# A change to a kernel

A Trainium2 kernel in Tile for eight cores. Each change is traced through the code before it is run; then its result is given, and at the end why.

## The inputs

From the reference program:

~~~python
kernel_name = 'mk_adaln_d1_jaxref_r8_c9245c'
~~~

The reference program's inputs, by name, type and shape, before any split over the cores:

~~~text
L0_attn_x: bfloat16 [4, 256, 256]
L0_attn_Wq: bfloat16 [256, 256]
L0_attn_bq: bfloat16 [256]
L0_attn_Wk: bfloat16 [256, 256]
L0_attn_bk: bfloat16 [256]
L0_attn_Wv: bfloat16 [256, 256]
L0_attn_bv: bfloat16 [256]
L0_attn_Wo: bfloat16 [256, 256]
L0_attn_bo: bfloat16 [256]
L0_ffn_router_weight: bfloat16 [64, 256]
L0_ffn_gate_up_proj: bfloat16 [64, 256, 192]
L0_ffn_down_proj: bfloat16 [64, 96, 256]
L0_c: bfloat16 [4, 256]
L0_wmod: bfloat16 [256, 1536]
~~~

## The kernel

This version passes the check below.

~~~python
import numpy as np
import ml_dtypes
import concourse.bass as bass
import concourse.tile as tile
from concourse import mybir
from concourse.libnrt import PhysicalAddress, get_dma_mask_from_physical, logical_to_physical_core_id
BF = mybir.dt.bfloat16
F32 = mybir.dt.float32
ACT = mybir.ActivationFunctionType
ALU = mybir.AluOpType
AX = mybir.AxisListType
ET = mybir.EngineType
GROUP = [list(range(8))]
def input_shard_spec():
    return {
        "L0_attn_x": (("core_a", "core_b"), None, None),
        "L0_c": (("core_a", "core_b"), None),
    }
def _tables():
    bf = ml_dtypes.bfloat16
    i = np.arange(128)
    ident = np.eye(128)
    tri = np.where(i[None, :] <= i[:, None], 0.0, -1e30)
    ltri = (i[:, None] < i[None, :]).astype(np.float64)
    blk = np.zeros((128, 128))
    blk[i, i // 16] = 1.0
    blk[i, 24 + i // 16] = 1.0
    cst = np.concatenate([tri, tri.T, ltri, -ident, blk, i[:, None] <= i[None, :]], axis=1)
    inv = 1.0 / 10000.0 ** (np.arange(8, dtype=np.float32) / np.float32(8))
    fr = np.arange(256, dtype=np.float32)[:, None] * inv[None, :]
    d = np.arange(128) % 16
    sgn = np.where(np.arange(128) % 2 == 0, -1.0, 1.0)[:, None]
    cos = np.cos(fr)[:, d // 2].T * 0.5
    sin = np.sin(fr)[:, d // 2].T * 0.5 * sgn
    par = (np.arange(128) // 16) % 2
    trig = np.zeros((2, 128, 1024))
    for hf in range(2):
        ca, sa = cos[:, hf * 128:hf * 128 + 128], sin[:, hf * 128:hf * 128 + 128]
        ms = [(par == e)[:, None] for e in range(2)]
        trig[hf] = np.concatenate([ca, cos[:, 0:128], sa, sin[:, 0:128]] + [t_ * m for m in ms for t_ in (ca, sa)], axis=1)
    core = np.zeros((8, 128, 16), np.float32)
    for p in range(8):
        core[p, :, 0] = 0.0 if p % 2 else -1e30
        core[p, :, 1:9] = (np.arange(8) < p)[None, :]
        core[p, :, 9] = p % 2
    return ident.astype(bf), cst.astype(bf), trig.astype(bf), core
def kernel(tc: tile.TileContext, ins: dict, outs: list) -> None:
    nc = tc.nc
    x, c = ins["L0_attn_x"], ins["L0_c"]
    wmod = ins["L0_wmod"]
    out = outs[0]
    id_np, cst_np, trig_np, core_np = _tables()
    id_d = nc.inline_tensor(id_np, name="k_id")
    cst_d = nc.inline_tensor(cst_np, name="k_cst")
    trig_d = nc.inline_tensor(trig_np, name="k_trig")
    core_d = nc.inline_tensor(core_np, name="k_core")
    V, A, P, G, SP = nc.vector, nc.scalar, nc.tensor, nc.gpsimd, nc.sync
    with tc.sbuf_pool(name="sb", bufs=1) as sb, tc.psum_pool(name="ps", bufs=6) as pp, tc.psum_pool(name="p1", bufs=1) as p1, \
            tc.sbuf_pool(name="wk", bufs=3) as wk, \
            tc.manual_schedule(engines={ET.PE, ET.Activation, ET.DVE, ET.Pool, ET.SP}):
        def bank(shape, dt=F32, name="pb"):
            return pp.tile(shape, dt, name=name, tag="bank")
        def S(shape, dt, name):
            return sb.tile(shape, dt, name=name)
        xb = S([128, 2, 256], BF, "xb")
        ident_t = S([128, 128], BF, "ident")
        ident = ident_t[:]
        crow = S([1, 256], BF, "crow")
        wnat = {nm: S([128, 2, 256], BF, "n" + nm) for nm in ("Wq", "Wk", "Wv", "Wo")}
        wm = S([128, 2, 1536], BF, "wm")
        cst = S([128, 6, 128], BF, "cst")
        trig = S([128, 1024], BF, "trig")
        trigk = trig[:, 0:512].rearrange("p (r t) -> p r t", r=2)
        trigq = trig[:, 512:1024].rearrange("p (s r t) -> p s r t", s=2, r=2)
        core = S([128, 16], F32, "core")
        rnat = S([64, 256], BF, "rnat")
        brow = S([2, 256], BF, "brow")
        bro2 = S([2, 256], BF, "bro2")
        brw2 = S([2, 256], BF, "brw2")
        def wsrc(nm):
            return ins["L0_attn_" + nm][:, :].rearrange("(k p) f -> p k f", p=128)
        zt = S([128, 512], BF, "zt")
        V.memset(zt[:], 0.0)
        ones = S([128, 128], BF, "ones")
        V.memset(ones[:], 1.0)
        mhalf = S([128, 1], F32, "mhalf")
        G.memset(mhalf[:], -0.5)
        warm = S([1, 1], F32, "warm")
        A.dma_start(out=crow[:], in_=c[:, :])
        A.dma_start(out=ident, in_=id_d[:, :])
        A.activation(warm[:], zt[0:1, 0:1], ACT.Tanh)
        A.dma_start(out=brow[0:1, :], in_=ins["L0_attn_bk"][:].unsqueeze(0))
        A.dma_start(out=brow[1:2, :], in_=ins["L0_attn_bq"][:].unsqueeze(0))
        SP.dma_start(out=xb[:, 0, :], in_=x[0, 0:128, :])
        SP.dma_start(out=xb[:, 1, :], in_=x[0, 128:256, :])
        SP.dma_start(out=wnat["Wq"][:], in_=wsrc("Wq"))
        SP.dma_start(out=wm[:, :, 0:512], in_=wmod[:, 0:512].rearrange("(k p) f -> p k f", p=128))
        G.dma_start(out=wnat["Wk"][:], in_=wsrc("Wk"))
        G.dma_start(out=bro2[0:1, :], in_=ins["L0_attn_bv"][:].unsqueeze(0))
        vpid = V.partition_id()
        xown = xb[:, bass.ds(vpid % 2, 1), :].squeeze(1)
        pid = SP.partition_id()
        SP.dma_start(out=trig[:], in_=trig_d[bass.ds(pid % 2, 1), :, :].squeeze(0))
        SP.dma_start(out=cst[:], in_=cst_d[:, :].rearrange("p (a b) -> p a b", a=6))
        SP.dma_start(out=wnat["Wv"][:], in_=wsrc("Wv"))
        SP.dma_start(out=core[:], in_=core_d[bass.ds(pid, 1), :, :].squeeze(0))
        SP.dma_start(out=wm[:, :, 512:1536], in_=wmod[:, 512:1536].rearrange("(k p) f -> p k f", p=128))
        SP.dma_start(out=wnat["Wo"][:], in_=wsrc("Wo"))
        SP.dma_start(out=rnat[:], in_=ins["L0_ffn_router_weight"][:, :])
        fy = p1.tile([128, 512], F32, name="fy", tag="y")
        def filler(n, fb=fy):
            for _ in range(n):
                P.matmul(fb[:], zt[:, 0:128], zt[:], start=True, stop=True)
        gu_d = ins["L0_ffn_gate_up_proj"]
        dn_d = ins["L0_ffn_down_proj"]
        NL = 8
        eg = 64 // NL
        gu = [S([128, eg, 2, 2, 96], BF, f"gu{g}") for g in range(NL)]
        dn = S([128, 48, 256], BF, "dn")
        dv = dn_d.rearrange("e i h -> (e i) h").rearrange("(j p) h -> p j h", p=128)
        def load_gu(eng, g):
            eng.dma_start(out=gu[g][:].rearrange("p e k w i -> p e (k w i)"), in_=gu_d[g * eg:(g + 1) * eg, :, :].rearrange("e (p k) f -> p e (k f)", k=2))
        for g in range(NL - 1):
            load_gu(SP, g)
        def load_dn(eng, a, b):
            eng.dma_start(out=dn[:, a:b, :], in_=dv[:, a:b, :])
        load_dn(SP, 24, 30)
        tri, triT, ltri, nident, blk, keep = (cst[:, i, :] for i in range(6))
        xh = S([128, 2, 256], BF, "xh")
        st = S([128, 3, 6], F32, "st")
        mv = S([128, 3, 2], F32, "mv")
        rs = S([128, 3], F32, "rs")
        ve = S([128, 3], F32, "ve")
        def stats(i, src):
            V.bn_stats(st[:, i, :], src)
            V.bn_aggr(mv[:, i, :], st[:, i, :])
            V.tensor_scalar(ve[:, i:i + 1], mv[:, i, 1:2], 1e-5, None, ALU.add)
            G.tensor_tensor(rs[:, i:i + 1], ve[:, i:i + 1], mhalf[:], ALU.pow)
        filler(5)
        stats(1, xb[:, 0, :])
        cps = bank([128, 2], F32, "cps")
        for k in range(2):
            P.matmul(cps[:, k:k + 1], crow[0:1, k * 128:(k + 1) * 128], ones[0:1, 0:1], start=True, stop=True)
        filler(2)
        cth = S([128, 2], F32, "cth")
        A.activation(cth[:], cps[:], ACT.Tanh, scale=0.5)
        cs2 = S([128, 2], F32, "cs2")
        csf = S([128, 2], F32, "csf")
        csb = S([128, 2, 2], BF, "csb")
        stats(0, xown)
        V.scalar_tensor_tensor(cs2[:], cth[:], 1.0, cps[:], ALU.add, ALU.mult)
        V.tensor_scalar(csb[:, :, 0], cs2[:], 0.5, None, ALU.mult)
        G.tensor_scalar(csf[:], cs2[:], 0.5, None, ALU.mult)
        G.tensor_tensor(csb[:, :, 1], csf[:], csb[:, :, 0], ALU.subtract)
        V.tensor_scalar(xh[:, 1, :], xb[:, 0, :], mv[:, 1, 0:1], rs[:, 1:2], ALU.subtract, ALU.mult)
        V.tensor_scalar(xh[:, 0, :], xown, mv[:, 0, 0:1], rs[:, 0:1], ALU.subtract, ALU.mult)
        b2 = brow[:].rearrange("r (a two) -> r a two", two=2)
        s2 = brw2[:].rearrange("r (a two) -> r a two", two=2)
        G.tensor_copy(s2[:, :, 0], b2[:, :, 1])
        G.tensor_copy(s2[:, :, 1], b2[:, :, 0])
        G.dma_start(out=bro2[1:2, :], in_=ins["L0_attn_bo"][:].unsqueeze(0))
        wT = {nm: S([128, 2, 256], BF, "T" + nm) for nm in ("Wk", "Wq")}
        wR = {nm: S([128, 2, 256], BF, "R" + nm) for nm in ("Wk", "Wq")}
        def wtr(nm):
            ps = bank([128, 2, 256], BF, "t" + nm)
            for o in range(2):
                for k in range(2):
                    P.transpose(ps[:, k, o * 128:(o + 1) * 128], wnat[nm][:, o, k * 128:(k + 1) * 128], ident)
            A.copy(wT[nm][:], ps[:])
            pv = ps[:].rearrange("p k (a two) -> p (k a) two", two=2)
            rv = wR[nm][:].rearrange("p k (a two) -> p (k a) two", two=2)
            A.copy(rv[:, :, 0], pv[:, :, 1])
            A.copy(rv[:, :, 1], pv[:, :, 0])
        mps = p1.tile([128, 12], F32, name="mps", tag="o")
        modc = S([128, 12], F32, "modc")
        def mod_mm(j, base, step, parts=1, dst=mps):
            n = 2 * parts
            for i in range(n):
                k, q = divmod(i, parts)
                P.matmul(dst[:, j:j + 1], wm[:, k, base:base + 127 * step + 1:step], csb[:, k, q:q + 1], start=(i == 0), stop=(i == n - 1))
        wtr("Wk")
        wtr("Wq")
        hps = bank([128, 2, 2, 128], BF, "hps")
        hT = S([128, 2, 2, 128], BF, "hT")
        for b in (1, 0):
            for k in range(2):
                P.transpose(hps[:, k, b, :], xh[:, b, k * 128:(k + 1) * 128], ident)
        for j in range(4):
            mod_mm(j, j * 128, 1)
        V.tensor_copy(modc[:, 0:2], mps[:, 0:2])
        V.tensor_scalar(modc[:, 2:4], mps[:, 2:4], 1.0, None, ALU.add)
        for k in range(2):
            V.tensor_scalar(hT[:, k], hps[:, k], modc[:, 2 + k:3 + k], modc[:, k:k + 1], ALU.mult, ALU.add)
        bps = bank([128, 2, 4], BF, "bps")
        for k in range(2):
            P.transpose(bps[:, k, 0:2], brow[:, k * 128:(k + 1) * 128], ident[0:2, 0:2])
            P.transpose(bps[:, k, 2:4], brw2[:, k * 128:(k + 1) * 128], ident[0:2, 0:2])
        bcol = S([128, 2, 4], F32, "bcol")
        V.tensor_copy(bcol[:], bps[:])
        qx = S([128, 2, 2, 128], BF, "qx")
        kT = S([128, 2, 2, 128], BF, "kT")
        def qk_mm(t):
            os = slice(t * 128, t * 128 + 128)
            kps = bank([128, 2, 256], F32, f"kps{t}")
            qps = bank([128, 2, 128], F32, f"qps{t}")
            for k in range(2):
                for r, w_ in enumerate((wT, wR)):
                    P.matmul(kps[:, r, :], w_["Wk"][:, k, os], hT[:, k].rearrange("p b t -> p (b t)"), start=(k == 0 and r == 0), stop=(k == 1), skip_group_check=True)
            for r, w_ in enumerate((wT, wR)):
                for k in range(2):
                    P.matmul(qps[:, r, :], w_["Wq"][:, k, os], hT[:, k, 0, :], start=(k == 0), stop=(k == 1))
            return kps, qps
        def qk_rope(t, kps, qps):
            qb = wk.tile([128, 2, 128], BF, name=f"qb{t}", tag="qb")
            kt = wk.tile([128, 2, 256], BF, name=f"kt{t}", tag="kt")
            if t == 0:
                for r in range(2):
                    V.scalar_tensor_tensor(kt[:, r, :], kps[:, r, :], bcol[:, t, 2 * r:2 * r + 1], trigk[:, r, :], ALU.add, ALU.mult)
            else:
                kb = wk.tile([128, 2, 256], BF, name=f"kb{t}", tag="kb")
                for r in range(2):
                    A.activation(kb[:, r, :], kps[:, r, :], ACT.Identity, bias=bcol[:, t, 2 * r:2 * r + 1])
                V.tensor_tensor(kt[:], kb[:], trigk, ALU.mult)
            for r in range(2):
                A.activation(qb[:, r, :], qps[:, r, :], ACT.Identity, bias=bcol[:, t, 2 * r + 1:2 * r + 2])
            V.tensor_tensor(kT[:, t].rearrange("p b t -> p (b t)"), kt[:, 0, :], kt[:, 1, :], ALU.add)
            qt = wk.tile([128, 2, 2, 128], BF, name=f"qt{t}", tag="qt")
            V.tensor_tensor(qt[:], qb[:].unsqueeze(1).broadcast_to([128, 2, 2, 128]), trigq, ALU.mult)
            V.tensor_tensor(qx[:, t], qt[:, :, 0, :], qt[:, :, 1, :], ALU.add)
        kq0 = qk_mm(0)
        kq1 = qk_mm(1)
        qk_rope(0, *kq0)
        qk_rope(1, *kq1)
        psv = bank([128, 2, 256], BF, "wtv")
        for o in range(2):
            for k in range(2):
                P.transpose(psv[:, k, o * 128:(o + 1) * 128], wnat["Wv"][:, o, k * 128:(k + 1) * 128], ident)
        wvT = S([128, 2, 256], BF, "wvT")
        A.copy(wvT[:], psv[:])
        filler(5)
        woS = S([128, 2, 256], BF, "woS")
        dgs = S([128, 4, 128], BF, "dgs")
        vx = S([128, 2, 16, 17], BF, "vx")
        G.memset(vx[:, 0, :, 16:17], 1.0)
        G.tensor_copy(vx[:, 1, :, 16], core[:, 9:10].broadcast_to([128, 16]))
        def v_mm(b):
            for k in range(2):
                P.matmul(vps[:, b, :], hT[:, k, b, :], wvT[:, k, :], start=(k == 0), stop=(k == 1))
        m4 = S([128, 2, 2, 2, 2, 2], F32, "m4")
        def pass1(t, pr):
            sps = [bank([128, 2, 2, 128], F32, f"sp{t}{pr}{r}") for r in range(2)]
            for s in range(2):
                for r in range(2):
                    rg = 2 * pr + r
                    rows = slice(32 * rg, 32 * rg + 32)
                    P.matmul(sps[r][:, s].rearrange("p b t -> p (b t)"), qx[rows, t, s, :], kT[rows, t].rearrange("p b t -> p (b t)"), start=(s == 0), stop=False, tile_position=(32 * rg, 0), skip_group_check=True)
            for r in range(2):
                P.matmul(sps[r][:, :, 0, :], ident, tri.unsqueeze(1).broadcast_to([128, 2, 128]), start=False, stop=True, skip_group_check=True)
            for r in range(2):
                V.tensor_reduce(m4[:, t, pr, r], sps[r][:], AX.X, ALU.max)
        mpad = [S([128, 128], BF, f"mpad{t}") for t in range(2)]
        mT = [S([128, 128], BF, f"mT{t}") for t in range(2)]
        for t in range(2):
            G.memset(mpad[t][:], 0.0)
        def mmax(t):
            mv_ = m4[:, t].rearrange("p a r s b -> p (a r) s b")
            mp4 = mpad[t][:].rearrange("p (r j) -> p r j", r=4)
            V.scalar_tensor_tensor(mp4[:, :, 0:2], mv_[:, :, :, 1], core[:, 0:1], mv_[:, :, :, 0], ALU.add, ALU.max)
            V.tensor_scalar(mp4[:, :, 2:4], mp4[:, :, 0:2], core[:, 0:1], None, ALU.subtract)
        def mtr(t):
            mtp = bank([128, 128], BF, f"mtp{t}")
            P.transpose(mtp[:], mpad[t][:], ident)
            V.tensor_copy(mT[t][:], mtp[:])
        pT = S([128, 2, 4, 2, 2, 128], BF, "pT")
        def pass2(t, pr):
            sps = [bank([128, 2, 2, 128], F32, f"st{t}{pr}{r}") for r in range(2)]
            for b in range(2):
                for s in range(2):
                    for r in range(2):
                        rg = 2 * pr + r
                        rows = slice(32 * rg, 32 * rg + 32)
                        P.matmul(sps[r][:, b, s, :], kT[rows, t, b, :], qx[rows, t, s, :], start=(b == 0 and s == 0), stop=False, tile_position=(32 * rg, 0), skip_group_check=True)
            for b in range(2):
                for s in range(2):
                    for r in range(2):
                        rg = 2 * pr + r
                        rows = slice(32 * rg, 32 * rg + 32)
                        col = 32 * rg + 2 * b + s
                        P.matmul(sps[r][:, b, s, :], nident[rows, col:col + 1].broadcast_to([32, 128]), mT[t][rows, :], start=False, stop=False, tile_position=(32 * rg, 0), skip_group_check=True)
            for r in range(2):
                rg = 2 * pr + r
                P.matmul(sps[r][:, 0], ident, triT.unsqueeze(1).broadcast_to([128, 2, 128]), start=False, stop=True, skip_group_check=True)
                A.activation(pT[:, t, rg].rearrange("p b s q -> p (b s q)"), sps[r][:].rearrange("p b s q -> p (b s q)"), ACT.Exp)
        def direct(t, pr, masked):
            sps = [bank([128, 2, 2, 128], F32, f"sd{t}{pr}{r}") for r in range(2)]
            for b in range(2):
                for s in range(2):
                    for r in range(2):
                        rg = 2 * pr + r
                        rows = slice(32 * rg, 32 * rg + 32)
                        P.matmul(sps[r][:, b, s, :], kT[rows, t, b, :], qx[rows, t, s, :], start=(b == 0 and s == 0), stop=not masked, tile_position=(32 * rg, 0), skip_group_check=True)
            for r in range(2):
                rg = 2 * pr + r
                if masked:
                    P.matmul(sps[r][:, 0], ident, triT.unsqueeze(1).broadcast_to([128, 2, 128]), start=False, stop=True, skip_group_check=True)
                A.activation(pT[:, t, rg].rearrange("p b s q -> p (b s q)"), sps[r][:].rearrange("p b s q -> p (b s q)"), ACT.Exp)
        def mask(t, pr, eng=V):
            pv = pT[:, t, 2 * pr:2 * pr + 2, 0]
            eng.tensor_tensor(pv, pv, keep.unsqueeze(1).unsqueeze(1).broadcast_to([128, 2, 2, 128]), ALU.mult)
        sq = S([128, 2, 4, 128], BF, "sq")
        mx2 = S([16, 2], F32, "mx2")
        okt = S([16, 1], BF, "okt")
        oki = S([1, 1], mybir.dt.int32, "oki")
        ops_ = []
        rec = S([128, 16], F32, "rec")
        ob = S([128, 16, 16], BF, "ob")
        oT = S([128, 2, 128], BF, "oT")
        def av_mm(t):
            ops_.append(p1.tile([128, 8, 17], F32, name="ops0", tag="o") if t == 0 else bank([128, 8, 17], F32, "ops1"))
            for rg in range(4):
                for s in range(2):
                    h = t * 8 + rg * 2 + s
                    for b in range(2):
                        P.matmul(ops_[t][:, h - 8 * t, :], pT[:, t, rg, b, s, :], vx[:, b, h, :], start=(b == 0), stop=(b == 1))
        def av_rec(t):
            hs = slice(8 * t, 8 * t + 8)
            V.reciprocal(rec[:, hs], ops_[t][:, :, 16])
        def av_norm(t):
            hs = slice(8 * t, 8 * t + 8)
            V.tensor_tensor(ob[:, hs, :], ops_[t][:, :, 0:16], rec[:, hs].unsqueeze(2).broadcast_to([128, 8, 16]), ALU.mult)
        def av_flip(t):
            otp = bank([128, 128], BF, f"otp{t}")
            P.transpose(otp[:], ob[:, 8 * t:8 * t + 8, :].rearrange("p h d -> p (h d)"), ident)
            V.tensor_copy(oT[:, t, :], otp[:])
        for t, eng in ((0, G), (1, V)):
            eng.tensor_tensor(sq[:, t, 2:4, :], kT[:, t], kT[:, t], ALU.mult)
            eng.tensor_tensor(sq[:, t, 0:2, :], qx[:, t], qx[:, t], ALU.mult)
        direct(0, 0, False)
        direct(0, 1, False)
        for j in range(4):
            mod_mm(4 + j, (512 if j < 2 else 1280) + (j % 2) * 128, 1, parts=2)
        filler(1)
        sg4 = S([128, 4], F32, "sg4")
        ab4 = S([128, 4], F32, "ab4")
        gcol = S([128, 4], F32, "gcol")
        xo = S([128, 256], BF, "xo")
        V.tensor_copy(xo[:], xown)
        V.tensor_scalar(sg4[:], mps[:, 4:8], 0.0, -0.5, ALU.is_ge, ALU.add)
        V.scalar_tensor_tensor(ab4[:], sg4[:], 4.0, mps[:, 4:8], ALU.mult, ALU.mult)
        V.scalar_tensor_tensor(gcol[:], ab4[:], 0.5, sg4[:], ALU.max, ALU.mult)
        nb = bank([16, 3, 128], F32, "nb")
        for t in range(2):
            for i in range(2):
                P.matmul(nb[:, 0, :], blk[:, 16 * t:16 * t + 16], sq[:, t, i, :], start=(t == 0 and i == 0), stop=(t == 1), skip_group_check=True)
            P.matmul(nb[:, 1:3, :], blk[:, 16 * t:16 * t + 16], sq[:, t, 2:4, :], start=False, stop=(t == 1), skip_group_check=True)
        V.tensor_reduce(mx2[:, 0:1], nb[:, 0, :], AX.X, ALU.max)
        V.tensor_reduce(mx2[:, 1:2], nb[:, 1:3, :], AX.XY, ALU.max)
        V.tensor_scalar(okt[:], mx2[:, 0:1], mx2[:, 1:2], 6400.0, ALU.mult, ALU.is_le)
        direct(1, 0, False)
        vps = bank([128, 2, 256], F32, "vps")
        v_mm(0)
        v_mm(1)
        direct(1, 1, True)
        okp = bank([1, 2], F32, "okp")
        P.matmul(okp[:, 0:1], ones[0:16, 0:1], okt[:], start=True, stop=True)
        filler(2)
        mask(0, 0)
        mask(0, 1)
        V.tensor_copy(vx[:, 0, :, 0:16], vps[:, 0].rearrange("p (h d) -> p h d", h=16))
        V.tensor_copy(oki[:], okp[:, 0:1])
        V.tensor_scalar(vx[:, 1, :, 0:16], vps[:, 1].rearrange("p (h d) -> p h d", h=16), core[:, 9:10], None, ALU.mult)
        for o in range(2):
            G.tensor_scalar(woS[:, o, :], wnat["Wo"][:, o, :], gcol[:, o:o + 1], None, ALU.mult)
        mask(1, 0, G)
        for o in range(4):
            G.tensor_scalar(dgs[:, o, :], ident, gcol[:, o:o + 1], None, ALU.mult)
        identf = S([128, 128], F32, "identf")
        G.tensor_copy(identf[:], ident)
        corb = S([1, 8], BF, "corb")
        G.tensor_copy(corb[:], core[0:1, 1:9])
        fin = S([128, 8, 256], BF, "fin")
        engs = (ET.PE, ET.Activation, ET.DVE)
        nok = nc.values_load(oki[0:1, 0:1], engines=engs)
        with tc.If(nok != 16, preferred_fallthrough_block=False):
            for t in range(2):
                for pr in range(2):
                    pass1(t, pr)
                mmax(t)
                mtr(t)
                for pr in range(2):
                    pass2(t, pr)
        aps = p1.tile([128, 256], F32, name="aps", tag="y")
        P.matmul(aps[:], ident, xo[:], start=True, stop=False, skip_group_check=True)
        av_mm(0)
        av_rec(0)
        av_norm(0)
        wops = bank([128, 2, 256], BF, "wops")
        for o in range(2):
            for k in range(2):
                P.transpose(wops[:, k, o * 128:(o + 1) * 128], woS[:, o, k * 128:(k + 1) * 128], ident)
        bps2 = bank([128, 2, 2], BF, "bps2")
        for k in range(2):
            P.transpose(bps2[:, k, :], bro2[:, k * 128:(k + 1) * 128], ident[0:2, 0:2])
        woT = S([128, 2, 256], BF, "woT")
        A.copy(woT[:], wops[:])
        bcb = S([128, 2, 2], BF, "bcb")
        A.copy(bcb[:], bps2[:])
        av_mm(1)
        av_rec(1)
        av_norm(1)
        av_flip(0)
        rps = bank([128, 2, 64], BF, "rps")
        for k in range(2):
            P.transpose(rps[:, k, :], rnat[:, k:k + 255:2], ident[0:64, 0:64])
        av_flip(1)
        for k in range(2):
            P.matmul(aps[:], bcb[:, k, 0:1].broadcast_to([128, 128]), woT[:, k, :], start=False, stop=False, skip_group_check=True)
        for o in range(2):
            P.matmul(aps[:, o * 128:(o + 1) * 128], bcb[:, o, 1:2].broadcast_to([128, 128]), dgs[:, o, :], start=False, stop=False, skip_group_check=True)
        P.matmul(aps[:], oT[:, 0, :], woT[:, 0, :], start=False, stop=False, skip_group_check=True)
        P.matmul(aps[:], oT[:, 1, :], woT[:, 1, :], start=False, stop=True, skip_group_check=True)
        A.activation(warm[:], zt[0:1, 0:1], ACT.Silu)
        x1 = S([128, 256], F32, "x1")
        fb = bank([128, 512], F32, "fill")
        filler(3, fb)
        gbp = bank([128, 256], F32, "gbp")
        for o in range(2):
            P.matmul(gbp[:, o * 128:(o + 1) * 128], ones[:], dgs[:, 2 + o, :], start=True, stop=True)
        mps2 = bank([128, 4], F32, "mps2")
        for j in range(4):
            mod_mm(j, (768 if j < 2 else 1024) + (j % 2), 2, dst=mps2)
        rwT = S([128, 2, 64], F32, "rwT")
        gb = S([128, 256], F32, "gb")
        A.copy(modc[:, 8:10], mps2[:, 0:2])
        A.activation(modc[:, 10:12], mps2[:, 2:4], ACT.Copy, bias=1.0)
        A.copy(rwT[:], rps[:])
        A.copy(gb[:], gbp[:])
        stats(2, aps[:])
        xc = S([128, 256], F32, "xc")
        V.tensor_scalar(xc[:], aps[:], mv[:, 2, 0:1], None, ALU.subtract)
        A.copy(x1[:], aps[:])
        dr = S([128, 128], F32, "dr")
        V.tensor_scalar(dr[:], identf[:], rs[:, 2:3], None, ALU.mult)
        h2ps = [bank([128, 128], F32, f"h2ps{k}") for k in range(2)]
        h2b = S([128, 2, 128], BF, "h2b")
        h2f = S([128, 2, 128], F32, "h2f")
        for k in range(2):
            P.matmul(h2ps[k][:], xc[:, k:k + 255:2], dr[:], start=True, stop=True)
        for k in range(2):
            V.tensor_scalar(h2b[:, k, :], h2ps[k][:], modc[:, 10 + k:11 + k], modc[:, 8 + k:9 + k], ALU.mult, ALU.add)
        for k in (1, 0):
            A.activation(h2f[:, k, :], h2ps[k][:], ACT.Identity, scale=modc[:, 10 + k:11 + k], bias=modc[:, 8 + k:9 + k])
        hU = S([128, 64, 96], BF, "hU")
        hW = S([128, 64, 96], BF, "hW")
        hWT = S([128, 48, 128], BF, "hWT")
        wtb = S([128, 64], F32, "wtb")
        yps = ypb = None
        def gate_up(g, fuse=False):
            gp = bank([128, 4, 96], F32, f"gp{g}")
            up = bank([128, 4, 96], F32, f"up{g}")
            gt, el = divmod(4 * g, eg)
            for k in range(2):
                for w, dst in enumerate((gp, up)):
                    P.matmul(dst[:], h2b[:, k, :], gu[gt][:, el:el + 4, k, w, :], start=(k == 0), stop=(k == 1))
            sg = wk.tile([128, 4, 96], BF, name=f"sg{g}", tag="sg")
            A.activation(sg[:], gp[:], ACT.Silu)
            if fuse:
                for e in range(4):
                    V.scalar_tensor_tensor(hW[:, 4 * g + e, :], sg[:, e, :], wtb[:, 4 * g + e:4 * g + e + 1], up[:, e, :], ALU.mult, ALU.mult)
            else:
                V.tensor_tensor(hU[:, 4 * g:4 * g + 4, :], sg[:], up[:], ALU.mult)
        def weigh(g):
            es = slice(4 * g, 4 * g + 4)
            V.tensor_tensor(hW[:, es, :], hU[:, es, :], wtb[:, es].unsqueeze(2).broadcast_to([128, 4, 96]), ALU.mult)
        def flip(g):
            pt = bank([128, 3, 128], BF, f"pt{g}")
            flat = hW[:, 4 * g:4 * g + 4, :].rearrange("p e i -> p (e i)")
            for j in range(3):
                P.transpose(pt[:, j, :], flat[:, j * 128:(j + 1) * 128], ident)
            A.copy(hWT[:, 3 * g:3 * g + 3, :], pt[:])
        LAST = (12, 13, 14)
        def down(g):
            for j in range(3 * g, 3 * g + 3):
                if g in LAST:
                    P.matmul(ypb[:], hWT[:, j, :], dns[:, j - 36, :], start=(j == 36), stop=(j == 44))
                else:
                    P.matmul(yps[:], hWT[:, j, :], dn[:, j, :], start=(j == 24), stop=(j == 23))
        lg = S([128, 64], F32, "lg")
        m8 = S([128, 8], F32, "m8")
        lg2 = S([128, 64], F32, "lg2")
        msk = S([128, 64], BF, "msk")
        nmx = S([128, 1], F32, "nmx")
        cnt = S([1, 64], BF, "cnt")
        call = S([1, 8, 64], BF, "call")
        th = S([128, 64], F32, "th")
        om = S([128, 64], F32, "om")
        em = S([128, 64], F32, "em")
        den = S([128, 1], F32, "den")
        gate_up(0)
        gate_up(1)
        lps = p1.tile([128, 64], F32, name="lps", tag="o")
        for k in range(2):
            P.matmul(lps[:], h2f[:, k, :], rwT[:, k, :], start=(k == 0), stop=(k == 1))
        V.tensor_copy(lg[:], lps[:])
        V.max(m8[:], lg[:])
        gate_up(2)
        V.match_replace(lg2[:], m8[:], lg[:], -3e38)
        V.tensor_scalar(nmx[:], m8[:, 0:1], -0.5, None, ALU.mult)
        V.tensor_tensor(msk[:], lg2[:], lg[:], ALU.is_lt)
        gate_up(3)
        A.activation(th[:], lg[:], ACT.Tanh, bias=nmx[:], scale=0.5)
        gate_up(4)
        cps2 = p1.tile([1, 64], F32, name="cps2", tag="o")
        P.matmul(cps2[:], ones[:, 0:1], msk[:], start=True, stop=True)
        V.tensor_copy(cnt[:], cps2[:])
        with tc.collective(replica_groups=GROUP, shared_outs=[call[:]], sems=1) as cc:
            (recv,) = cc.sems
            inc = cc.remote_dma_broadcast_einops(call[:], cnt[:], remote_sem=recv, repeat="R p f -> S p R f")
            V.tensor_copy(gu[NL - 1][0:1, 0, 0, 0, 0:1], cnt[:, 0:1])
            load_gu(SP, NL - 1)
            for a, b in ((36, 48), (30, 36), (0, 12), (12, 24)):
                load_dn(SP, a, b)
            cc.wait_inc(recv, inc, acquire=[call[:]])
        G.memset(fin[:], 0.0)
        dns = S([128, 9, 256], BF, "dns")
        for j in range(9):
            G.tensor_tensor(dns[:, j, :], dn[:, 36 + j, :], gb[:], ALU.mult)
        V.tensor_scalar(om[:], th[:], -1.0, 1.0, ALU.mult, ALU.add)
        gate_up(5)
        V.reciprocal(om[:], om[:])
        gate_up(6)
        V.scalar_tensor_tensor(em[:], th[:], 1.0, om[:], ALU.add, ALU.mult)
        gate_up(7)
        V.scalar_tensor_tensor(em[:], em[:], 1.0, msk[:], ALU.mult, ALU.mult, accum_out=den[:])
        gate_up(8)
        V.reciprocal(den[:], den[:])
        gate_up(9)
        V.tensor_scalar(em[:], em[:], den[:], None, ALU.mult)
        pps = p1.tile([128, 64], F32, name="pps", tag="o")
        P.matmul(pps[:], ltri, msk[:], start=True, stop=False)
        for r in range(8):
            P.matmul(pps[:], corb[0:1, r:r + 1].broadcast_to([1, 128]), call[0:1, r, :], start=False, stop=(r == 7))
        V.scalar_tensor_tensor(wtb[:], pps[:], 127.5, em[:], ALU.is_lt, ALU.mult)
        yps = p1.tile([128, 256], F32, name="yps", tag="y")
        ypb = p1.tile([128, 256], F32, name="ypb", tag="o")
        weigh(8)
        gate_up(10, True)
        flip(8)
        weigh(9)
        gate_up(11, True)
        flip(9)
        gate_up(12, True)
        flip(10)
        weigh(0)
        gate_up(13, True)
        flip(11)
        weigh(1)
        gate_up(14, True)
        flip(12)
        gate_up(15, True)
        ahead = [2, 3, 4, 5, 6, 7]
        flips = [13, 14, 15, 0, 1, 2, 3, 4, 5, 6, 7]
        downs = [8, 9, 10, 11, 15, 0, 1, 2, 3, 4, 5, 6, 7]
        flip(flips.pop(0))
        while flips:
            if ahead:
                weigh(ahead.pop(0))
            flip(flips.pop(0))
            down(downs.pop(0))
        for g in downs + list(LAST):
            down(g)
        z = S([128, 256], F32, "z")
        V.tensor_tensor(z[:], yps[:], gb[:], ALU.mult)
        V.tensor_tensor(z[:], z[:], x1[:], ALU.add)
        x2 = S([128, 256], BF, "x2")
        V.tensor_tensor(x2[:], ypb[:], z[:], ALU.add)
        ov = out.rearrange("b (s t) f -> t (b s) f", s=2)
        SP.dma_start(out=ov[:, 0, :], in_=x2[:])
        with tc.collective(replica_groups=GROUP, shared_outs=[fin[:]], sems=1) as cc:
            (recv,) = cc.sems
            for arm in tc.SwitchCoreId([ET.Pool]):
                rank = arm.logical % 8
                node4 = arm.node_id_4
                root = logical_to_physical_core_id(arm.logical - rank, node4, trn_type="TRN2")
                pa = PhysicalAddress.from_phys(root)
                mask = get_dma_mask_from_physical(arm.pa.phys, root)
                if rank:
                    cc.remote_dma(fin[:, rank, :], x2[:], remote_sem=recv, pid=pa.pnc, routing_id=pa.rid, dma_engine_mask=mask)
                else:
                    cc.wait_entry_barrier(synchronizes=[fin[:]])
                    total = 0
                    for r in range(1, 8):
                        src = logical_to_physical_core_id(arm.logical + r, node4, trn_type="TRN2")
                        total += bin(get_dma_mask_from_physical(src, root)).count("1")
                    cc.wait_inc(recv, total, acquire=[fin[:]])
        SP.dma_start(out=ov[:, 1:4, :], in_=fin[:, 1:4, :])
        A.dma_start(out=ov[:, 4:8, :], in_=fin[:, 4:8, :])
~~~

## The check

Each version is built for the chip and then run in the instruction-level simulator with its race detector on. The run must end, and the outputs must be finite and agree with the reference within bounds. A version can fail by a data race, a semaphore race, a deadlock, NaN or inf, wrong values, a read of memory that it has not written, or a refusal by the build. The simulator fills memory that was never written with NaN and refuses most reads of bytes that still belong to an earlier tile. Tile gives a tile its slot at its first write; tiles of one tag take their slots in the order in which the code first writes them, while other ready work may be reordered; a deadlock over slots is found when the kernel is built.

## Change 1, to the kernel above

~~~diff
--- before.py
+++ after.py
@@ -124,7 +124,6 @@
             load_gu(SP, g)
         def load_dn(eng, a, b):
             eng.dma_start(out=dn[:, a:b, :], in_=dv[:, a:b, :])
-        load_dn(SP, 24, 30)
         tri, triT, ltri, nident, blk, keep = (cst[:, i, :] for i in range(6))
         xh = S([128, 2, 256], BF, "xh")
         st = S([128, 3, 6], F32, "st")
@@ -516,10 +515,6 @@
         with tc.collective(replica_groups=GROUP, shared_outs=[call[:]], sems=1) as cc:
             (recv,) = cc.sems
             inc = cc.remote_dma_broadcast_einops(call[:], cnt[:], remote_sem=recv, repeat="R p f -> S p R f")
-            V.tensor_copy(gu[NL - 1][0:1, 0, 0, 0, 0:1], cnt[:, 0:1])
-            load_gu(SP, NL - 1)
-            for a, b in ((36, 48), (30, 36), (0, 12), (12, 24)):
-                load_dn(SP, a, b)
             cc.wait_inc(recv, inc, acquire=[call[:]])
         G.memset(fin[:], 0.0)
         dns = S([128, 9, 256], BF, "dns")
@@ -528,6 +523,10 @@
         V.tensor_scalar(om[:], th[:], -1.0, 1.0, ALU.mult, ALU.add)
         gate_up(5)
         V.reciprocal(om[:], om[:])
+        V.tensor_copy(gu[NL - 1][0:1, 0, 0, 0, 0:1], om[0:1, 0:1])
+        load_gu(SP, NL - 1)
+        for a, b in ((24, 30), (36, 48), (30, 36), (0, 12), (12, 24)):
+            load_dn(SP, a, b)
         gate_up(6)
         V.scalar_tensor_tensor(em[:], th[:], 1.0, om[:], ALU.add, ALU.mult)
         gate_up(7)
~~~

### Trace

1. The hunks.
   - Hunk 1 removes `load_dn(SP, 24, 30)`, the early write of `dn[:, 24:30, :]`.
   - Hunk 2 removes from the first collective the one-element write of `gu[7]` out of `cnt`, the load of `gu[7]`, and the four loads of `dn` (36-48, 30-36, 0-12, 12-24).
   - Hunk 3 adds, after `V.reciprocal(om[:], om[:])`, a one-element write of `gu[7]` out of `om`, the load of `gu[7]`, and five loads of `dn` in the order 24-30, 36-48, 30-36, 0-12, 12-24. No semaphore, pool tag or shape changes.

2. Coverage of `dn`. The five ranges are 0-12, 12-24, 24-30, 30-36 and 36-48. Together they cover all 48 columns once, as before. The tile is [128, 48, 256] BF under its own name in the pool `sb` with bufs=1, so no other tile shares its tag. The set of bytes loaded is complete; only their place in the code differs.

3. `gu[7]`. The question is whether a reader comes before its load. In `gate_up`, `gt, el = divmod(4 * g, eg)` with eg = 8. For g = 0 this gives (0, 0), and for g = 5 it gives (2, 4). For g = 13 it gives (6, 4), for g = 14 (7, 0) and for g = 15 (7, 4). The first reader of `gu[7]` is therefore `gate_up(14, True)`, well after the new `load_gu(SP, NL - 1)`. The earlier `range(NL - 1)` loop loads 0 to 6 only. The load follows the one-element copy as a write after a write on the same tile, which Tile orders. This place closes.

4. The new copy `V.tensor_copy(gu[NL - 1][0:1, 0, 0, 0, 0:1], om[0:1, 0:1])`. Its source is F32 and its destination BF, one element in SBUF at partition 0. VectorE does such a cast, and there is one tensor input, so the two-quadrant hazard does not arise. `om` is written by `V.tensor_scalar(om[:], th[:], ...)` and then by the reciprocal in place, both earlier in the code. The copy reads initialized data and is legal.

5. The collective with its loads taken out. What remains is the broadcast of `cnt` into `call`, then `cc.wait_inc(recv, inc, acquire=[call[:]])`. None of the removed lines increments `recv`, and none of them writes `call` or `cnt`. The wait keeps its source of increments, so no semaphore fault follows from the removal.

6. Readers of `dn`, in code order. There are two places: `G.tensor_tensor(dns[:, j, :], dn[:, 36 + j, :], gb[:], ALU.mult)` for j in 0..8, and `down(g)` with `dn[:, j, :]`.
   - The `down` calls start after `flip(13)`, far below the new loads. `down(8)` reads columns 24 to 26, `down(11)` 33 to 35, `down(15)` 45 to 47 and `down(7)` 21 to 23. All of these are loaded by then.
   - The `dns` loop stands directly after `G.memset(fin[:], 0.0)` and `dns = S(...)`. After it come `V.tensor_scalar(om[:], ...)`, `gate_up(5)`, `V.reciprocal(om[:], om[:])`, and only then the new loads.

7. What does the `dns` loop read? At j = 0 it reads `dn[:, 36, :]`, at j = 4 `dn[:, 40, :]`, at j = 8 `dn[:, 44, :]`. The only write of columns 36 to 47 is now `load_dn(SP, 36, 48)`, which stands below the loop. With hunk 1 the write of 24-30 is gone from above as well, so no write to any byte of `dn` precedes the read.

8. Could the load still arrive first? Tile derives dependencies from the order in which the code issues the accesses. A read followed by a write becomes a write-after-read edge, so the DMA of 36-48 is held until the nine GpSimd multiplies have finished. The ordering therefore forces the wrong sense: the multiplies must run on unfilled bytes on every schedule. Because the edge exists, this is not an unordered access and not a data race.

9. Consequence of that read. A tile gets its slot at its first write, and here the first access to `dn` is a read. The tile thus has no written contents when `dns` is formed. If the read were executed anyway, the bytes would be NaN fill, and `down(12)`, `down(13)` and `down(14)` would carry them through `dns` into `ypb` and `x2`. The primary fault is the read itself.

10. Weighing. `gu[7]`, `om`, the collective's wait and the `down` reads hold. The certain fault is the `dns` loop reading `dn[:, 36:45, :]` before any load of it, met ahead of any later NaN. A builder complaint about the unallocated tile would be the same fault seen earlier. The forecast is a failure as a read of memory never written.

Verdict before the run: it reads memory that it has not written, or goes out of bounds (chance of passing: 2 in 100).

### Result

The version read memory that it had not written, or went out of bounds.

~~~text
concourse.bass_interp.WorkerFailure: Worker process crashed during simulation: 2 (exit code 1), 3 (exit code 1), 5 (exit code 1), 8 (exit code 1)
Worker 2 raised RuntimeError: Attempt to read data for sbuf tensor dn_161 (id: 33) accessed memory that's uninitialized
(The other workers' errors are in this exception's `raised`, and on stderr.)
~~~

## Trying a fix

Step 7 found it: `dn_161` in the message is the tile `dn`, and the uninitialized read is the `dns` loop's of columns 36 to 44, above `load_dn(SP, 36, 48)`. The multiplies must follow the moved loads. The list names workers 2, 3, 5 and 8; the quoted error is worker 2's.

~~~diff
--- before.py
+++ after.py
@@ -519,6 +519,4 @@
         G.memset(fin[:], 0.0)
         dns = S([128, 9, 256], BF, "dns")
-        for j in range(9):
-            G.tensor_tensor(dns[:, j, :], dn[:, 36 + j, :], gb[:], ALU.mult)
         V.tensor_scalar(om[:], th[:], -1.0, 1.0, ALU.mult, ALU.add)
         gate_up(5)
@@ -528,4 +526,6 @@
         for a, b in ((24, 30), (36, 48), (30, 36), (0, 12), (12, 24)):
             load_dn(SP, a, b)
+        for j in range(9):
+            G.tensor_tensor(dns[:, j, :], dn[:, 36 + j, :], gb[:], ALU.mult)
         gate_up(6)
         V.scalar_tensor_tensor(em[:], th[:], 1.0, om[:], ALU.add, ALU.mult)
~~~

Every read of `dn` now stands below its load, so Tile makes the nine multiplies wait for the 36-48 transfer. `gb` is written earlier, and `down(12)` to `down(14)` still follow the loop. No other GpSimd instruction is crossed, and no tile, tag or count is added. The remaining risk is a second fault hidden in the emptied collective; that seems unlikely. Chance of passing: 90 in 100.

The patched version passed the check.

The pass confirms that the nine multiplies only had to stand below the 36-48 load, and the feared second fault in the collective did not show; the patched version was not run on a chip. The patch cures the fault with the order the data needs and keeps all of change 1. No other reader of `dn` needs mending.

## Why change 1 failed

Tile takes dependencies from the order in which the code issues accesses, so a load issued after its reader becomes a write after the read and cannot supply the data. In the kernel that passed first, the loop stood below the collective block that held the load of columns 36 to 47, and that order protected it.

A chip would be harmed too, by the code: the multiply would take whatever SBUF held, and `dns` feeds `ypb` and `x2`. Not run on a chip.

The trace in hindsight. The forecast rests on the real cause. Step 7 decided it, by finding that the only write of columns 36 to 47 stood below the loop; step 8 gave the sense of the edge. The recounts in steps 2 and 3 hold: five ranges cover 48 columns, and `gu[7]` is first read by `gate_up(14, True)`. Step 9 leans on how Tile treats a read of an unwritten tile, and step 10 allowed for a complaint by the builder; the result shows that the build went through and the simulator refused the read. That the collective, the `om` copy and the moved load of `gu[7]` hold is supported by the patched version, which keeps them.

To carry over. When loads are moved later in a Tile kernel, list every reader that needs the data of each loaded column range and check that it still stands below the load in code order, since a load issued after its reader is ordered behind it.
